# A change to a kernel

A Trainium2 kernel in raw Bass. Each change is traced through the code before it is run; then its result is given, and at the end why.

## The inputs

From the reference program:

~~~python
kernel_name = 'mk_flamingo_gated_d4_seqx_r8_4550b6'
~~~

The reference program's inputs, by name, type and shape:

~~~text
x: float32 [64, 64, 128]
ctx_1024: float32 [64, 64, 128]
fside_Bx16xSxS2_0: float32 [64, 16, 64, 64]
fside_SxS2_0: float32 [64, 64]
mask_Bx1xSxS2_ik1: int32 [64, 1, 64, 64]
mask_BxS2_bf0: bool [64, 64]
g_xattn: float32 [4]
g_ffn: float32 [4]
L0_xattn_Wq: float32 [128, 128]
L0_xattn_bq: float32 [128]
L0_xattn_Wk: float32 [128, 128]
L0_xattn_bk: float32 [128]
L0_xattn_Wv: float32 [128, 128]
L0_xattn_bv: float32 [128]
L0_xattn_Wo: float32 [128, 128]
L0_xattn_bo: float32 [128]
L0_ffn_Wg: float32 [128, 16]
L0_ffn_w1: float32 [16, 128, 512]
L0_ffn_w2: float32 [16, 512, 128]
L1_xattn_Wq: float32 [128, 128]
L1_xattn_bq: float32 [128]
L1_xattn_Wk: float32 [128, 128]
L1_xattn_bk: float32 [128]
L1_xattn_Wv: float32 [128, 128]
L1_xattn_bv: float32 [128]
L1_xattn_Wo: float32 [128, 128]
L1_xattn_bo: float32 [128]
L1_ffn_W_fc: float32 [512, 128]
L1_ffn_ln_w: float32 [512]
L1_ffn_ln_b: float32 [512]
L1_ffn_W_proj: float32 [128, 512]
L2_xattn_W: float32 [128, 128]
L2_xattn_b: float32 [128]
L2_ffn_gate_w: float32 [128, 8]
L2_ffn_gate_b: float32 [8]
L2_ffn_w1: float32 [8, 128, 512]
L2_ffn_b1: float32 [8, 512]
L2_ffn_w2: float32 [8, 512, 128]
L2_ffn_b2: float32 [8, 128]
L2_ffn_ln_g: float32 [128]
L2_ffn_ln_b: float32 [128]
L3_xattn_Wq: float32 [128, 512]
L3_xattn_Wkv: float32 [128, 1024]
L3_xattn_null_kv: float32 [2, 64]
L3_xattn_ln_q_g: float32 [512]
L3_xattn_ln_q_b: float32 [512]
L3_xattn_ln_out_g: float32 [512]
L3_xattn_ln_out_b: float32 [512]
L3_xattn_Wout: float32 [512, 128]
L3_ffn_Wr: float32 [128, 8]
L3_ffn_W1: float32 [8, 128, 512]
L3_ffn_W3: float32 [8, 128, 512]
L3_ffn_W2: float32 [8, 512, 128]
~~~

## The kernel

This version passes the check below. Parts that the changes do not touch are left out, as marked.

~~~python
from contextlib import ExitStack
import concourse.bass as bass
from concourse import mybir
F32 = mybir.dt.float32
BF16 = mybir.dt.bfloat16
I32 = mybir.dt.int32
U32 = mybir.dt.uint32
U8 = mybir.dt.uint8
ALU = mybir.AluOpType
ACT = mybir.ActivationFunctionType
AX = mybir.AxisListType
P = 128
B, S, D = 64, 64, 128
T = B * S
NT = T // P
H16, DH = 16, 8
HALF = H16 // 2
LN_EPS = 1e-5
UNROLL = 8
CHUNK = 256
MAX_SLOTS = 40 * CHUNK
L2_STRIDE = T + CHUNK
ROW = D + 4
# ... lines 24 to 30 left out
        sb = self.sb
# ... lines 32 to 34 left out
        self.rstd = sb("rstd", [P, NT])
        self.nmr = sb("nmr", [P, NT])
        self.ctxT = sb("ctxT", [P, T])
        self.ident = sb("ident", [P, P])
        self.ones = sb("ones", [1, P])
        self.gates = sb("gates", [P, 8])
        self.tables = {}
        for layer, slots, top in (("l0", T, 1), ("l2", 8 * L2_STRIDE + CHUNK, 2), ("l3", MAX_SLOTS, 2)):
            self.tables[layer, "in"] = nc.dram_tensor(f"{layer}_rows_in", (slots, ROW), F32).ap()
            self.tables[layer, "out"] = nc.dram_tensor(f"{layer}_rows_out", (top * T, D), F32).ap()
    def sb(self, name, shape, dt=F32):
        return self.ctx.enter_context(self.nc.sbuf_tensor(name, shape, dt))
# ... lines 47 to 56 left out
    def sb(self, name, shape, dt=F32):
        return self.ctx.enter_context(self.nc.sbuf_tensor(f"{self.name}_{name}", shape, dt))
    def ps(self, name, shape, dt=F32):
# ... lines 60 to 63 left out
def reused(eng, sem, value):
    if not isinstance(value, int) or value > 0:
        eng.wait_ge(sem, value)
# ... lines 67 to 73 left out
        turned = [ph.ps(f"turned{k}", [P, G * P]) for k in range(2)]
        x_in, g_in, ctx_in = ph.sem("x_in"), ph.sem("g_in"), [ph.sem("ctx_in0"), ph.sem("ctx_in1")]
        filled, ident_done = ph.sem("filled"), ph.sem("ident_done")
        turned_ready, ctxT_done = ph.sem("turned_ready"), ph.sem("ctxT_done")
        summed, gates_done = ph.sem("summed"), ph.sem("gates_done")
# ... lines 79 to 121 left out
def statistics(nc, ph, core, name=""):
# ... lines 123 to 129 left out
        V = nc.vector
# ... lines 131 to 135 left out
        V.scalar_tensor_tensor(out=gap[:, :], in0=gap[:, :], scalar=0.25, in1=gap[:, :], op0=ALU.mult, op1=ALU.mult).then_inc(stepped, 1)
# ... lines 137 to 151 left out
        V.scalar_tensor_tensor(out=core.nmr[:, :], in0=core.mean[:, :], scalar=-1.0, in1=core.rstd[:, :], op0=ALU.mult, op1=ALU.mult
                               ).then_inc(nmr_ready, 1)
        dve.wait_ge(nmr_ready, 1)
    return on_vector, nmr_ready
def attention16(nc, core, name, gate, w_dram, b_dram, neg_steps, side=None, fills=(), routing=None):
    G = 4
    HG = H16 // G
    R = P // G
    SIDE = 4
    with Phase(nc, name) as ph:
        w = ph.sb("w", [P, 4, D])
        bias = ph.sb("bias", [P, 3])
        bo = ph.sb("bo", [P, D])
        shift = ph.sb("shift", [P, D])
        which = ph.sb("which", [P, H16])
        own = ph.sb("own", [P, HG])
        xn = ph.sb("xn", [P, 2, D])
        xnT = ph.sb("xnT", [P, P])
# ... lines 170 to 182 left out
        ps_t = ph.ps("ps_t", [P, HALF, P])
        ps_a = ph.ps("ps_a", [P, 512])
        ps_b = ph.ps("ps_b", [P, 512])
        ps_x, ps_q, ps_k, ps_v = ps_a[:, 0:P], ps_a[:, 0:P], ps_a[:, P:2 * P], ps_a[:, 2 * P:4 * P]
        ps_o, ps_oT, ps_y = ps_b[:, 0:18 * HALF], ps_b[:, 2 * P:3 * P], ps_b[:, 3 * P:4 * P]
# ... lines 188 to 198 left out
        ps_l = ps_b[:, 18 * HALF:18 * HALF + 64]
        turned_tile = ps_t[:, 0:4, :].rearrange("p j k -> p (j k)")
        if routing is not None:
            r, wg_dram, cap, route_gate = routing
# ... lines 203 to 207 left out
        for table in fills:
            blocks = table.rearrange("(n p a) d -> n p a d", p=P, a=FILL)
            fill_parts += [(blocks[n, :, :, :], table.shape[1]) for n in range(table.shape[0] // P // FILL)]
        block = ph.ctx.enter_context(nc.Block())
        def is_tile(t):
# ... lines 213 to 219 stand in the diff
                sp.dma_start(w[:, k, :], w_dram[k]).then_inc(s["w_in"], 16)
            for k in range(3):
                sp.dma_start(bias[:, k:k + 1], b_dram[k].rearrange("(r a) -> r a", a=1)).then_inc(s["b_in"], 16)
# ... lines 223 to 242 left out
        def _(pool):
# ... lines 244 to 252 left out
            for h in range(2):
                rows = slice(64 * h, 64 * h + 64)
# ... lines 255 to 271 left out
            def shifted(t):
                if not is_tile(t):
                    return
                pool.wait_ge(s["shift_gated"], 1)
                pool.wait_ge(s["xn_ready"], t + 1)
                pool.tensor_tensor(core.x[:, t, :], core.x[:, t, :], shift[:, :], ALU.add).then_inc(s["x_shifted"], 1)
            if routing is not None:
                router.prepare(pool)
            for i in range(-5, LAST):
                side_add(i + 3)
                spread(i + 4)
                shifted(i + 4)
# ... lines 284 to 292 stand in the diff
        def _(pe):
            pe.wait_ge(s["w_in"], 64)
# ... lines 295 to 298 left out
            def turn_x(t):
                if not is_tile(t):
                    return
                pe.wait_ge(s["xn_ready"], t + 1)
                reused(pe, s["k_ready"], t)
                reused(pe, s["v_ready"], 2 * min(t - 2, NT))
                nc.tensor.transpose(ps_x, xn[:, t % 2, :], core.ident[:, :]).then_inc(s["xnT_ps"], 1)
# ... lines 306 to 319 left out
            def scores(t):
# ... lines 321 to 325 left out
                for g in range(G):
                    rows = slice(R * g, R * g + R)
# ... lines 328 to 360 left out
                nc.tensor.transpose(ps_oT, o[:, :], core.ident[:, :]).then_inc(s["oT_ps"], 1)
# ... lines 362 to 365 left out
                nc.tensor.matmul(ps_y, oT[:, :], w[:, 3, :], start=True, stop=True).then_inc(s["y_ps"], 1)
            def route_scores(t):
                if quad(t - 4) < 0 and quad(t - 5) < 0:
                    return
                if is_tile(t):
                    pe.wait_ge(s["oT_ready"], t + 1)
                else:
                    pe.wait_ge(s["x_ready"], NT)
                router.logits(pe, quad(t - 4), ps_l)
                router.positions(pe, quad(t - 5), ps_l)
# ... lines 376 to 395 left out
            def normalised(t):
                if not is_tile(t):
                    return
                reused(act, s["xnT_ps"], t - 1)
                nc.scalar.activation(xn[:, t % 2, :], core.x[:, t, :], ACT.Identity, scale=core.rstd[:, t:t + 1], bias=core.nmr[:, t:t + 1]
                                     ).then_inc(s["xn_ready"], 1)
            def turned_x(t):
                if not is_tile(t):
                    return
                act.wait_ge(s["xnT_ps"], t + 1)
                reused(act, s["q_ready"], t)
                nc.scalar.copy(xnT[:, :], ps_x).then_inc(s["xnT_ready"], 1)
# ... lines 408 to 427 left out
            def turned(t):
                if not is_tile(t):
                    return
                for k in range(2):
                    act.wait_ge(s["pT_ps"], 2 * t + k + 1)
                    reused(act, s["o_ps"], t)
                    nc.scalar.copy(pT[:, 4 * k:4 * k + 4, :], ps_t[:, 4 * k:4 * k + 4, :]).then_inc(s["pT_ready"], 1)
# ... lines 435 to 462 left out
            V.tensor_tensor(shift[:, :], ps_y, bo[:, :], ALU.add).then_inc(s["shift_ready"], 1)
# ... lines 464 to 504 left out
            def residual(t):
                if not is_tile(t):
                    return
                dve.wait_ge(s["x_shifted"], t + 1)
                dve.wait_ge(s["y_ps"], t + 1)
                V.scalar_tensor_tensor(out=core.x[:, t, :], in0=ps_y, scalar=core.gates[:, gate:gate + 1],
                                       in1=core.x[:, t, :], op0=ALU.mult, op1=ALU.add).then_inc(s["x_ready"], 1)
# ... lines 512 to 542 left out
        core = Core(nc, ctx)
# ... lines 544 to 568 left out
        self.top, self.experts = top, experts
        self.rows_in, self.rows_out = core.tables[layer, "in"], core.tables[layer, "out"]
        self.slot = ph.sb("slot", [P, top, NT], U32)
# ... lines 572 to 575 left out
class Router:
    QUAD = 4
    def __init__(self, nc, ph, core, r, wg_dram, stride, bg_dram=None, cap=None, clamp=None):
        self.nc, self.core, self.r = nc, core, r
        self.wg_dram, self.bg_dram, self.stride, self.cap, self.clamp = wg_dram, bg_dram, stride, cap, clamp
        E, top, Q = r.experts, r.top, self.QUAD
        sb = lambda name, shape, dt=F32: ph.sb(f"rt_{name}", shape, dt)
        self.wg, self.bg = sb("wg", [P, E]), sb("bg", [P, E])
        self.rows = sb("rows", [P, NT, top, ROW])
# ... lines 585 to 587 left out
        self.before, self.ones = sb("before", [P, P]), sb("ones", [P, P])
        self.small = [sb(f"small{k}", [P, Q]) for k in range(6)]
        self.rstd, self.nmr = sb("rstd", [P, NT]), sb("nmr", [P, NT])
# ... lines 591 to 604 left out
            self.counted, self.used, self.ends = sb("count", [P, E]), sb("used", [P, E]), [sb(f"ends{k}", [P, E]) for k in range(2)]
# ... lines 606 to 619 left out
    def load(self, sp):
        sp.dma_start(self.wg[:, :], self.wg_dram).then_inc(self.s["wg_in"], 16)
        if self.bg_dram is not None:
            sp.dma_start(self.bg[:, :], self.bg_dram.rearrange("(a n) -> a n", a=1).broadcast_to([P, self.r.experts])
                         ).then_inc(self.s["wg_in"], 16)
    def prepare(self, pool):
        s, E, top = self.s, self.r.experts, self.r.top
# ... lines 627 to 643 left out
            pool.tensor_copy(self.starts[:, :], self.starts_i[:, :]).then_inc(s["filled"], 1)
        pool.tensor_copy(self.rows[:, :, :, D], self.token_i[:, :, :]).then_inc(s["ids_ready"], 1)
# ... lines 646 to 652 left out
        V, core, at = self.nc.vector, self.core, self.tiles(q)
# ... lines 654 to 660 left out
        V.scalar_tensor_tensor(out=gap, in0=gap, scalar=0.25, in1=gap, op0=ALU.mult, op1=ALU.mult).then_inc(self.s["step"], 1)
# ... lines 662 to 670 left out
        V.scalar_tensor_tensor(out=self.nmr[:, at], in0=mean, scalar=-0.5, in1=self.rstd[:, at], op0=ALU.mult, op1=ALU.mult
                               ).then_inc(self.s["stats_ready"], 1)
    def statistics_on_pool(self, pool, q, summed):
        if not self.is_quad(q):
            return
        s, core, at = self.s, self.core, self.tiles(q)
        gap, spread, mean, veps, half, _ = (ap[:, :] for ap in self.small)
# ... lines 678 to 695 left out
        pool.tensor_tensor(self.nmr[:, at], mean, self.rstd[:, at], ALU.mult).then_inc(s["stats_ready"], 1)
# ... lines 697 to 703 left out
    def normalise(self, act, q):
        if not self.is_quad(q):
            return
        act.wait_ge(self.s["stats_ready"], q + 1)
        top = self.r.top
# ... lines 709 to 714 stand in the diff
        pe.wait_ge(self.s["rows_ready"], (q + 1) * self.QUAD)
        reused(pe, self.s["turned_ready"], q)
        for g in range(self.QUAD):
            last = self.nc.tensor.transpose(ps[:, g * P:(g + 1) * P], self.rows[:, q * self.QUAD + g, 0, 0:D], self.core.ident[:, :])
        last.then_inc(self.s["turned_ps"], 1)
    def turned(self, act, q, ps):
        if not self.is_quad(q):
            return
        act.wait_ge(self.s["turned_ps"], q + 1)
        reused(act, self.s["lg_ps"], q)
        self.nc.scalar.copy(self.xT[:, :], ps[:, 0:self.QUAD * P]).then_inc(self.s["turned_ready"], 1)
    def logits(self, pe, q, ps):
# ... lines 727 to 736 left out
    def read(self, dve, q, ps):
        if not self.is_quad(q):
            return
        V, E, at, s = self.nc.vector, self.r.experts, self.tiles(q), self.s
# ... lines 741 to 746 left out
        if self.bg_dram is not None:
            read = V.tensor_tensor(lg, src, self.over_tokens(self.bg[:, :]), ALU.add)
        elif self.clamp is not None:
            read = V.tensor_scalar(lg, src, self.clamp, -self.clamp, ALU.min, ALU.max)
        else:
            read = V.tensor_copy(lg, src)
        read.then_inc(s["lg_read"], 1)
    def choose(self, dve, q):
        if not self.is_quad(q):
            return
        V, E, at, s = self.nc.vector, self.r.experts, self.tiles(q), self.s
# ... lines 758 to 791 left out
    def count(self, dve, q):
        if not self.is_quad(q):
            return
        V, s = self.nc.vector, self.s
# ... lines 796 to 800 left out
    def slots(self, dve, q, ps):
        if not self.is_quad(q):
            return
        V, E, Q, at, s = self.nc.vector, self.r.experts, self.QUAD, self.tiles(q), self.s
# ... lines 805 to 808 left out
        V.tensor_tensor(self.spot[:, :, :], pos, self.over_tokens(self.base[:, :]), ALU.add).then_inc(s["pos_read"], 1)
# ... lines 810 to 812 left out
        top = self.r.top
# ... lines 814 to 816 left out
        V.tensor_copy(self.r.slot[:, :, at], self.spot_of[:, :, :]).then_inc(s["slots_ready"], 1)
        dve.wait_ge(s["slots_ready"], q + 1)
    def scatter(self, pool, q):
# ... lines 820 to 825 left out
        for k in range(r.top):
            for t in range(q * self.QUAD, (q + 1) * self.QUAD):
                pool.indirect_dma_start(
# ... lines 829 to 834 stand in the diff
        pe.wait_ge(self.s["seen_ready"], NT // self.QUAD + 1)
        pe.wait_ge(self.s["pos_read"], NT // self.QUAD)
# ... lines 837 to 839 left out
        V, E, NC, s, r = self.nc.vector, self.r.experts, MAX_SLOTS // CHUNK, self.s, self.r
# ... lines 841 to 877 left out
    def exponents(self, act, temp):
        act.wait_ge(self.s["gap_ready"], 1)
        self.nc.scalar.activation(self.wsum[:, :], self.wsum[:, :], ACT.Exp, scale=1.0 / temp).then_inc(self.s["exp_ready"], 1)
# ... lines 881 to 887 left out
        V = self.nc.vector
# ... lines 889 to 892 left out
    def gaps(self, dve):
        self.nc.vector.tensor_tensor(self.wsum[:, :], self.best[:, 1, :], self.best[:, 0, :], ALU.subtract).then_inc(self.s["gap_ready"], 1)
    def weights(self, dve, sum_eps, gate):
        V, w = self.nc.vector, self.r.weight
        dve.wait_ge(self.s["exp_ready"], 1)
        self._step(dve, V.tensor_scalar(w[:, 0, :], self.wsum[:, :], 1.0, sum_eps, ALU.add, ALU.add))
        self._step(dve, V.reciprocal(w[:, 0, :], w[:, 0, :]))
        if gate is not None:
            self._step(dve, V.tensor_scalar(w[:, 0, :], w[:, 0, :], self.core.gates[:, gate:gate + 1], None, ALU.mult))
        self._step(dve, V.tensor_tensor(w[:, 1, :], self.wsum[:, :], w[:, 0, :], ALU.mult))
def route(nc, core, name, r, gate, wg_dram, cap, bg_dram=None, temp=1.0, sum_eps=0.0, clamp=None):
    E, top = r.experts, r.top
# ... lines 905 to 923 left out
        before = ph.sb("before", [P, P])
        ones = ph.sb("ones", [P, P])
        total = ph.sb("total", [P, NT])
        ps_x = [ph.ps(f"ps_x{k}", [P, G * P]) for k in range(2)]
        ps_l = ph.ps("ps_l", [P, 512])
# ... lines 929 to 949 left out
            pool.memset(ones[:, :], 1.0).then_inc(sems["filled"], 1)
            pool.iota(iota_i[:, :], [[1, E]], base=0, channel_multiplier=0).then_inc(sems["filled"], 1)
            if cap is None:
                pool.iota(starts_i[:, :], [[CHUNK, NC]], base=0, channel_multiplier=0).then_inc(sems["filled"], 1)
            pool.iota(token_i[:, :], [[P, NT]], base=0, channel_multiplier=1).then_inc(sems["filled"], 1)
            pool.memset(xn_all[:, :, D + 1:ROW], 0.0).then_inc(sems["filled"], 1)
            pool.wait_ge(sems["filled"], 5 if cap is None else 4)
# ... lines 957 to 964 left out
                    pool.wait_ge(sems["scattered"], 16 * NT * k)
# ... lines 966 to 977 left out
            def turn(c):
                pe.wait_ge(sems["xn_ready"], G * (c + 1))
                reused(pe, sems["xT_ready"], c - 1)
                for g in range(G):
                    last = nc.tensor.transpose(ps_x[c % 2][:, g * P:(g + 1) * P], xn_all[:, c * G + g, 0:D], core.ident[:, :])
                last.then_inc(sems["xT_ps"], 1)
            def logits(c):
                pe.wait_ge(sems["xT_ready"], c + 1)
                for g in range(G):
                    t = c * G + g
                    last = nc.tensor.matmul(ps_l[:, t * E:(t + 1) * E], xT[:, c % 2, g * P:(g + 1) * P], wg[:, :], start=True, stop=True)
                last.then_inc(sems["l_ps"], 1)
# ... lines 990 to 1118 left out
def experts(nc, core, name, r, sets, inner, w1_dram, w2_dram, act_func, w3_dram=None, b1_dram=None, b2_dram=None, dynamic=False):
    F = w1_dram.shape[2]
    FC = F // P
    A = CHUNK // P
    BUFS = 4 if inner == 1 else 2
    STEP = BUFS * inner
    ROWS = 4 if STEP % 4 == 0 else 5
# ... lines 1126 to 1195 left out
            def turn(u, c):
                pe.wait_ge(rows_in[c % ROWS], u * (16 * (STEP // ROWS)) + 16 * (c // ROWS + 1))
                reused(pe, xT_ready, u * STEP + c)
                for a in range(A):
                    last = nc.tensor.transpose(ps_x[:, a * P:(a + 1) * P], rows[:, c % ROWS, a, 0:D], core.ident[:, :])
                last.then_inc(xT_ps, 1)
# ... lines 1202 to 1367 left out
def ternary_ffn(nc, core, name, gate, wfcT_dram, wprojT_dram, ln_w, ln_b):
    F = wfcT_dram.shape[1]
# ... lines 1370 to 1445 left out
            def turn_x(t, k):
                pe.wait_ge(s["xn_ready"], t + 1)
                reused(pe, s["xnT_ready"], t - 1)
                nc.tensor.transpose(ps_x[k][:, :], xn[:, k, :], core.ident[:, :]).then_inc(s["xnT_ps"], 1)
# ... lines 1450 to 1477 left out
            def turned_x(t, k):
                act.wait_ge(s["xnT_ps"], t + 1)
                reused(act, s["h_ps"], t - 1)
                nc.scalar.copy(xnT[:, k, :], ps_x[k][:, :]).then_inc(s["xnT_ready"], 1)
# ... lines 1482 to 1542 left out
            def residual(t, k):
                dve.wait_ge(s["y_ps"], t + 1)
                V.scalar_tensor_tensor(out=core.x[:, t, :], in0=ps_y[k][:, :], scalar=core.gates[:, gate:gate + 1],
                                       in1=core.x[:, t, :], op0=ALU.mult, op1=ALU.add).then_inc(s["x_ready"], 1)
                dve.wait_ge(s["x_ready"], t + 1)
                dve.wait_ge(s["w_in"], 64)
                V.bn_stats(core.bn[:, t, :], core.x[:, t, :]).then_inc(s["summed"], 1)
# ... lines 1550 to 1555 left out
def attention1(nc, core, name, gate, wT_dram, b_dram, ctx_dram, pad_dram, r, gate_w, gate_b, temp):
# ... lines 1557 to 1559 left out
    with Phase(nc, name) as ph:
# ... lines 1561 to 1623 left out
            def turn_x(c):
                if not is_step(c):
                    return
                pe.wait_ge(s["xn_ready"], c * G + G)
                reused(pe, s["xnT_ready"], c)
                for g in range(G):
                    last = nc.tensor.transpose(ps_x[:, g * P:(g + 1) * P], xn[:, c * G + g, :], core.ident[:, :])
                last.then_inc(s["xnT_ps"], 1)
# ... lines 1632 to 1680 left out
            def turned_x(c):
                if not is_step(c):
                    return
                act.wait_ge(s["xnT_ps"], c + 1)
                reused(act, s["p_ps"], c)
                nc.scalar.copy(xnT[:, :], ps_x[:, :]).then_inc(s["xnT_ready"], 1)
# ... lines 1687 to 1701 left out
            def turned(c):
                if not is_step(c):
                    return
                act.wait_ge(s["pT_ps"], c + 1)
                reused(act, s["o_ps"], c)
                nc.scalar.copy(pT[:, :], ps_t[:, :]).then_inc(s["pT_ready"], 1)
# ... lines 1708 to 1716 left out
        def _(dve):
# ... lines 1718 to 1743 left out
            def residual(c):
# ... lines 1745 to 1760 left out
            for i in range(-3, NSTEP + 3):
# ... lines 1762 to 1768 left out
                router.read(dve, i - 2, ps_l)
                router.choose(dve, i - 2)
                router.count(dve, i - 2)
# ... lines 1772 to 1783 stand in the diff
        wqT = ph.sb("wqT", [P, J, P])
        wqq = ph.sb("wqq", [P, P])
        wqg = ph.sb("wqg", [P, I])
        wkv = ph.sb("wkv", [P, 2 * I])
        wout = ph.sb("wout", [P, J, D])
        w_log = ph.sb("w_log", [P, J, D])
        w_out = ph.sb("w_out", [P, J, D])
        lq = ph.sb("lq", [P, 2, I])
# ... lines 1792 to 1794 left out
        shift = ph.sb("shift", [P, D])
# ... lines 1796 to 1810 stand in the diff
        nmk0 = ph.sb("nmk0", [P, H])
        nmk = ph.sb("nmk", [P, H])
        kc = ph.sb("kc", [P, I + H])
# ... lines 1814 to 1821 left out
        rq = ph.sb("rq", [P, 2, J])
# ... lines 1823 to 1831 stand in the diff
        ps_o = ph.ps("ps_o", [P, 2, 512])
        ps_ym = ph.ps("ps_ym", [P, 512])
        ps_x, ps_y, ps_m = ps_q[:, 0:P], ps_ym[:, 0:D], ps_ym[:, D:2 * D]
# ... lines 1835 to 1848 stand in the diff
        def _(sp):
            def load(dst, src):
                sp.dma_start(dst, src).then_inc(s["w_in"], 16)
# ... lines 1852 to 1855 left out
            load(wout[:, :, :], wout_dram.rearrange("(j p) d -> p j d", p=P))
            load(wkv[:, :], wkv_dram)
            load(lq[:, 1, :], lnq_b.rearrange("(a n) -> a n", a=1).broadcast_to([P, I]))
# ... lines 1859 to 1864 stand in the diff
            pool.memset(ones[:, :], 1.0).then_inc(s["filled"], 1)
            pool.memset(v[:, :, HD:E1], 1.0).then_inc(s["filled"], 1)
            pool.wait_ge(s["w_in"], 16 * W_DMAS)
# ... lines 1868 to 1883 stand in the diff
                pool.wait_ge(s["rk_ready"], t + 1)
                reused(pool, s["o_ps"], t - 1)
                pool.tensor_tensor(cms[:, t % 2, :, :, :], cmb[:, :, :, :], rk[:, :, :].unsqueeze(3).broadcast_to([P, 2, J, E1]), ALU.mult
                                   ).then_inc(s["cms_ready"], 1)
            def query_centred(t):
                if not is_tile(t):
# ... lines 1890 to 1904 stand in the diff
                pool.wait_ge(s["ek_ready"], t + 1)
                reused(pool, s["cmb_ready"], t)
                en = ek[:, I:I + H].rearrange("p (j b) -> p b j", b=2)
                pool.tensor_tensor(nvt[:, :, :, :], en.unsqueeze(3).broadcast_to([P, 2, J, E1]),
                                   nv[:, :].unsqueeze(1).unsqueeze(1).broadcast_to([P, 2, J, E1]), ALU.mult).then_inc(s["nvt_ready"], 1)
            def shifted(t):
                if not is_tile(t):
# ... lines 1912 to 1928 stand in the diff
            pe.wait_ge(s["wq_centred"], 1)
            for j in range(J):
                last = nc.tensor.transpose(ps_t[:, j * P:(j + 1) * P], wqg[:, j * P:(j + 1) * P], core.ident[:, :])
# ... lines 1932 to 1943 left out
            pe.wait_ge(s["wqq_ready"], 1)
            pe.wait_ge(s["wqg_ready"], 1)
            def turn_x(t):
# ... lines 1947 to 1954 stand in the diff
                reused(pe, s["v_ready"], t)
# ... lines 1956 to 1958 left out
                last.then_inc(s["k_ps"], 1)
# ... lines 1960 to 1969 stand in the diff
                pe.wait_ge(s["kc_ready"], 2 * t + 1)
                nc.tensor.matmul(ps_kv[:, :], core.ctxT[:, t * P:(t + 1) * P], wkv[:, I:2 * I], start=True, stop=True).then_inc(s["v_ps"], 1)
            def turn_keys(t):
                if not is_tile(t):
# ... lines 1974 to 1979 stand in the diff
            def turn_outputs(t):
# ... lines 1981 to 2010 left out
            def outputs(t):
# ... lines 2012 to 2016 left out
                for j in range(J):
                    for h in range(2):
                        for b in range(2):
                            rows = slice(64 * h, 64 * h + 64)
                            last = nc.tensor.matmul(o_view[64 * b:64 * b + 64, h, j, :], qT[rows, j, b, :], cms[rows, t % 2, b, j, :], start=True, stop=True)
                last.then_inc(s["o_ps"], 1)
            def project_out(t):
# ... lines 2024 to 2045 stand in the diff
            act.wait_ge(s["wqT_ps"], 1)
            nc.scalar.copy(wqT[:, :, :].rearrange("p j d -> p (j d)"), ps_t[:, :]).then_inc(s["wqT_ready"], 1)
            act.wait_ge(nmr_ready, 1)
            act.wait_ge(s["filled"], 3)
# ... lines 2050 to 2065 stand in the diff
                act.wait_ge(s["kS_ps"], t + 1)
                reused(act, s["cm_ps"], t)
                nc.scalar.copy(kS[:, :], ps_t[:, :]).then_inc(s["kS_ready"], 1)
# ... lines 2069 to 2080 left out
            def values(t):
                if not is_tile(t):
                    return
# ... lines 2084 to 2096 stand in the diff
                act.wait_ge(s["qc_ready"], t + 1)
                reused(act, s["qT_ps"], t)
                nc.scalar.activation(pq[:, :], qc[:, :, :].rearrange("p h d -> p (h d)"), ACT.Exp).then_inc(s["pq_ready"], 1)
            def key_exponents(t):
                if not is_tile(t):
                    return
                act.wait_ge(s["kc_ready"], 2 * t + 2)
# ... lines 2104 to 2125 stand in the diff
            V.tensor_scalar(nnk[:, :], nk[:, :], -1.0, None, ALU.mult).then_inc(s["nnk_ready"], 1)
            V.memset(nv[:, HD:E1], 1.0).then_inc(s["nv_scaled"], 1)
            dve.wait_ge(s["wq_mean"], 1)
# ... lines 2129 to 2135 stand in the diff
            dve.wait_ge(s["logged"], 1)
            dve.wait_ge(s["colsum_ps"], 1)
            V.scalar_tensor_tensor(out=w_out[:, :, :], in0=ps_kv[:, 0:D].unsqueeze(1).broadcast_to([P, J, D]), scalar=-1.0 / I, in1=w_log[:, :, :],
# ... lines 2139 to 2147 left out
            def key_centred(t):
# ... lines 2149 to 2154 left out
                V.tensor_tensor(kc[:, 0:I].rearrange("p (c k) -> p c k", k=S), ps_kv[:, :].rearrange("p (c k) -> p c k", k=S),
                                nmk[:, :].unsqueeze(2).broadcast_to([P, H, S]), ALU.add).then_inc(s["kc_ready"], 1)
                V.tensor_scalar(kc[:, I:I + H], nmk[:, :], nk[:, :], None, ALU.add).then_inc(s["kc_ready"], 1)
            def query_squares(t):
# ... lines 2159 to 2171 stand in the diff
                dve.wait_ge(s["cm_ps"], t + 1)
# ... lines 2173 to 2176 left out
            def key_denominators(t):
                if not is_tile(t):
# ... lines 2179 to 2190 stand in the diff
                dve.wait_ge(s["o_ps"], t + 1)
                V.reciprocal(rq[:, :, :], o_view[:, :, :, HD]).then_inc(s["rq_ready"], 1)
# ... lines 2193 to 2204 left out
            def output_mean(t):
# ... lines 2206 to 2208 left out
                V.bn_aggr(mo[:, t, :], bo[:, :]).then_inc(s["mo_ready"], 1)
            def output_variance(t):
# ... lines 2211 to 2251 stand in the diff
        side = ph.sb("side_mask", [P, S])
        neg_in = ph.sem("neg_in")
        halved = ph.sem("halved")
        def dma(sp):
            for b in range(2):
                rows = slice(64 * b, 64 * b + 64)
# ... lines 2258 to 2276 left out
    with Phase(nc, "l2f") as ph:
# ... lines 2278 to 2283 left out
                b1_dram=a["L2_ffn_b1"], b2_dram=a["L2_ffn_b2"], dynamic=True)
# ... lines 2285 to 2297 stand in the diff
    "fside_Bx16xSxS2_0": lambda a: a.transpose(0, 2, 1, 3),
    "mask_BxS2_bf0": lambda a: a.reshape(-1, 2, a.shape[1]).transpose(1, 0, 2).reshape(2, -1),
# ... lines 2300 to 2332 left out
~~~

## The check

Each version is built for the chip and then run in the instruction-level simulator with its race detector on. The run must end, and the outputs must be finite and agree with the reference within bounds. A version can fail by a data race, a semaphore race, a deadlock, NaN or inf, wrong values, a read of memory that it has not written, or a refusal by the build. The simulator fills memory that was never written with NaN and refuses most reads of bytes that still belong to an earlier tile. The race detector takes semaphore waits and drains, with what follows from them, as order. Queue order serves between TensorE's matmuls and transposes, except in the row-tile case below; on another engine it does not order a compute instruction's write after an earlier compute instruction's read, whatever the distance. It also counts as data races, when nothing orders them, two engines on one PSUM bank and 32-partition quadrant, reads included; two matmuls from different row tiles of one tiling mode into one bank and quadrant; and two Pool instructions in which different Q7 cores both read or both write the same 16 partitions, the cores being counted from each operand's start partition. A wait on an engine's compute instruction covers its earlier compute instructions. Most reads of SBUF or PSUM bytes last written under another tensor's name are refused, padding included.

## Change 1, to the kernel above

~~~diff
--- before.py
+++ after.py
@@ -213,7 +213,7 @@
             return 0 <= t < NT
         def quad(t):
             return t // 4 if t % 4 == 3 else -1
-        LAST = NT if routing is None else NT + 6
+        LAST = NT if routing is None else NT + 9
         @block.sync
         def _(sp):
             for k in range(4):
@@ -284,9 +284,9 @@
                 if routing is not None:
                     router.statistics_on_pool(pool, quad(i - 1), s["summed"])
                     router.normalise_on_pool(pool, quad(i - 1))
-                    if quad(i - 6) == 0:
+                    if i == 9:
                         pool.wait_ge(own_filled, 16 * own_parts)
-                    router.scatter(pool, quad(i - 6))
+                    router.scatter_tile(pool, i - 9)
             if routing is not None:
                 router.scattered(pool)
         @block.tensor
@@ -709,6 +709,12 @@
         for t in range(q * self.QUAD, (q + 1) * self.QUAD):
             self.nc.scalar.activation(self.rows[:, t, :, 0:D], self.core.x[:, t, :].unsqueeze(1).broadcast_to([P, top, D]), ACT.Identity,
                                       scale=self.rstd[:, t:t + 1], bias=self.nmr[:, t:t + 1]).then_inc(self.s["rows_ready"], 1)
+    def normalise_tile(self, act, t):
+        if not 0 <= t < NT:
+            return
+        act.wait_ge(self.s["stats_ready"], t // self.QUAD + 1)
+        self.nc.scalar.activation(self.rows[:, t, :, 0:D], self.core.x[:, t, :].unsqueeze(1).broadcast_to([P, self.r.top, D]), ACT.Identity,
+                                  scale=self.rstd[:, t:t + 1], bias=self.nmr[:, t:t + 1]).then_inc(self.s["rows_ready"], 1)
     def turn(self, pe, q, ps):
         if not self.is_quad(q):
             return
@@ -829,6 +835,18 @@
                     out=r.rows_in, out_offset=bass.IndirectOffsetOnAxis(ap=r.slot[:, k, t:t + 1], axis=0),
                     in_=self.rows[:, t, k, :], in_offset=None, bounds_check=r.rows_in.shape[0] - 1, oob_is_err=False
                 ).then_inc(s["scattered"], 16)
+    def scatter_tile(self, pool, t):
+        if not 0 <= t < NT:
+            return
+        r, s = self.r, self.s
+        pool.wait_ge(s["ids_ready"], 2)
+        pool.wait_ge(s["rows_ready"], t + 1)
+        pool.wait_ge(s["slots_ready"], t // self.QUAD + 1)
+        for k in range(r.top):
+            pool.indirect_dma_start(
+                out=r.rows_in, out_offset=bass.IndirectOffsetOnAxis(ap=r.slot[:, k, t:t + 1], axis=0),
+                in_=self.rows[:, t, k, :], in_offset=None, bounds_check=r.rows_in.shape[0] - 1, oob_is_err=False
+            ).then_inc(s["scattered"], 16)
     def scattered(self, pool):
         pool.wait_ge(self.s["scattered"], 16 * NT * self.r.top)
     def totals(self, pe, ps):
@@ -1772,12 +1790,13 @@
             router.gaps(dve)
             router.allot(dve, ps_l[:, 256:512])
             router.weights(dve, 0.0, None)
-def linear_attention(nc, core, name, gate, wq_dram, wkv_dram, null_kv, lnq_g, lnq_b, lno_g, lno_b, wout_dram):
+def linear_attention(nc, core, name, gate, wq_dram, wkv_dram, null_kv, lnq_g, lnq_b, lno_g, lno_b, wout_dram, r, wr_dram, cap, route_gate):
     HD = 64
     H = 8
     I = H * HD
     J = I // P
     E1 = HD + 1
+    AHEAD = 4
     with Phase(nc, name) as ph:
         wq = ph.sb("wq", [P, I])
         wqm = ph.sb("wqm", [P, 2])
@@ -1796,15 +1815,14 @@
         nk = ph.sb("nk", [P, 1])
         nnk = ph.sb("nnk", [P, 1])
         nv = ph.sb("nv", [P, E1])
-        half = ph.sb("half", [P, 1])
-        xn = ph.sb("xn", [P, 3, D])
-        xnT = ph.sb("xnT", [P, P])
+        half = ph.sb("half", [P, 2])
+        xn = ph.sb("xn", [P, 4, D])
+        xnT = ph.sb("xnT", [P, 3, P])
         xm = ph.sb("xm", [P, D])
         qsq = ph.sb("qsq", [P, NT])
-        ve = ph.sb("ve", [P, NT])
-        rs = ph.sb("rs", [P, NT])
-        qs = ph.sb("qs", [P, I])
-        qb = ph.sb("qb", [P, H, HD])
+        var = ph.sb("var", [P, NT + AHEAD, 2])
+        root = ph.sb("root", [P, NT + AHEAD, 2])
+        qb = ph.sb("qb", [P, 2, H, HD])
         nmq = ph.sb("nmq", [P, H])
         qc = ph.sb("qc", [P, H, HD])
         pq = ph.sb("pq", [P, I])
@@ -1823,9 +1841,6 @@
         o1 = ph.sb("o1", [P, 2, I])
         bo = ph.sb("bo", [P, 6])
         mo = ph.sb("mo", [P, NT, 2])
-        vo = ph.sb("vo", [P, NT])
-        ro = ph.sb("ro", [P, NT])
-        rg = ph.sb("rg", [P, NT])
         oT = ph.sb("oT", [P, I])
         ps_q, ps_kv, ps_t = (ph.ps(n, [P, I]) for n in ("ps_q", "ps_kv", "ps_t"))
         ps_cm = ph.ps("ps_cm", [P, 2, 512])
@@ -1835,14 +1850,18 @@
         cm_view = ps_cm[:, :, 0:J * E1].rearrange("p b (j e) -> p b j e", e=E1)
         o_view = ps_o[:, :, 0:J * E1].rearrange("p h (j e) -> p h j e", e=E1)
         s = {n: ph.sem(n) for n in (
-            "w_in filled wq_summed wq_mean wq_centred wqT_ps wqT_ready wqq_ps wqq_ready wqg_ready logged colsum_ps folded nv_scaled "
+            "w_in filled wout_gated wq_summed wq_mean wq_centred wqT_ps wqT_ready wqq_ps wqq_ready wqg_ready logged colsum_ps folded nv_scaled "
             "shift_ps shift_ready nnk_ready "
-            "xn_ready x_shifted xnT_ps xnT_ready q_ps m_ps qsq_ready ve_ready rs_ready qs_ready qb_ready mq_ready qc_ready pq_ready qT_ps qT_ready "
+            "xn_ready x_shifted xnT_ps xnT_ready q_ps m_ps qsq_ready ve_ready roots_ready qb_ready mq_ready qc_ready pq_ready qT_ps qT_ready "
             "k_ps mk0_ready mk_ready kc_ready ek_ready kS_ps kS_ready v_ps v_ready nvt_ready cm_ps cmb_ready rk_ready cms_ready "
-            "o_ps rq_ready o1_ready bo_ready mo_ready vo_ready ro_ready rg_ready oT_ps oT_ready y_ps x_ready summed").split()}
+            "o_ps rq_ready o1_ready bo_ready mo_ready vo_ready oT_ps oT_ready y_ps x_ready summed").split()}
         root_on_vector, nmr_ready = statistics(nc, ph, core)
         block = ph.ctx.enter_context(nc.Block())
         W_DMAS = 11
+        router = Router(nc, ph, core, r, wr_dram, cap, cap=cap, clamp=1e4)
+        ps_l = ps_ym[:, 2 * D:2 * D + 64]
+        def quad(t):
+            return t // 4 if t % 4 == 3 else -1
         def is_tile(t):
             return 0 <= t < NT
         @block.sync
@@ -1859,6 +1878,7 @@
             for b in range(2):
                 load(nk[64 * b:64 * b + 64, :], null_kv[0:1, :].rearrange("a d -> d a"))
                 load(nv[64 * b:64 * b + 64, 0:HD], null_kv[1:2, :].broadcast_to([64, HD]))
+            router.load(sp)
         @block.gpsimd
         def _(pool):
             pool.memset(half[:, :], -0.5).then_inc(s["filled"], 1)
@@ -1868,16 +1888,15 @@
             pool.wait_ge(s["filled"], 3)
             pool.wait_ge(s["nv_scaled"], 2)
             pool.wait_ge(s["shift_ready"], 1)
-            def output_root(t):
-                if not is_tile(t):
-                    return
-                pool.wait_ge(s["vo_ready"], t + 1)
-                pool.tensor_tensor(ro[:, t:t + 1], vo[:, t:t + 1], half[:, :], ALU.pow).then_inc(s["ro_ready"], 1)
-            def query_root(t):
-                if not is_tile(t):
-                    return
-                pool.wait_ge(s["ve_ready"], t + 1)
-                pool.tensor_tensor(rs[:, t:t + 1], ve[:, t:t + 1], half[:, :], ALU.pow).then_inc(s["rs_ready"], 1)
+            def roots(t):
+                if not -AHEAD <= t < NT:
+                    return
+                if is_tile(t + AHEAD):
+                    pool.wait_ge(s["ve_ready"], t + AHEAD + 1)
+                if is_tile(t):
+                    pool.wait_ge(s["vo_ready"], t + 1)
+                own = slice(0 if is_tile(t + AHEAD) else 1, 2 if is_tile(t) else 1)
+                pool.tensor_tensor(root[:, t + AHEAD, own], var[:, t + AHEAD, own], half[:, own], ALU.pow).then_inc(s["roots_ready"], 1)
             def key_norm(t):
                 if not is_tile(t):
                     return
@@ -1890,15 +1909,8 @@
                     return
                 pool.wait_ge(s["mq_ready"], t + 1)
                 reused(pool, s["pq_ready"], t)
-                pool.tensor_tensor(qc[:, :, :], qb[:, :, :], nmq[:, :].unsqueeze(2).broadcast_to([P, H, HD]), ALU.add
+                pool.tensor_tensor(qc[:, :, :], qb[:, t % 2, :, :], nmq[:, :].unsqueeze(2).broadcast_to([P, H, HD]), ALU.add
                                    ).then_inc(s["qc_ready"], 1)
-            def query_offset(t):
-                if not is_tile(t):
-                    return
-                pool.wait_ge(s["qs_ready"], t + 1)
-                reused(pool, s["mq_ready"], t)
-                reused(pool, s["qc_ready"], t)
-                pool.tensor_tensor(qb[:, :, :].rearrange("p h d -> p (h d)"), qs[:, :], lq[:, 1, :], ALU.add).then_inc(s["qb_ready"], 1)
             def null_values(t):
                 if not is_tile(t):
                     return
@@ -1912,17 +1924,19 @@
                     return
                 pool.wait_ge(s["xn_ready"], t + 1)
                 pool.tensor_tensor(core.x[:, t, :], core.x[:, t, :], shift[:, :], ALU.add).then_inc(s["x_shifted"], 1)
-            for i in range(-5, NT + 1):
-                output_root(i)
-                query_root(i + 3)
-                key_norm(i + 2)
+            router.prepare(pool)
+            for i in range(-6, NT + 11):
                 query_centred(i + 2)
+                key_norm(i + 1)
+                router.scatter_tile(pool, i - 11)
+                roots(i)
+                shifted(i + 4)
                 null_values(i + 3)
-                query_offset(i + 3)
-                shifted(i + 4)
+            router.scattered(pool)
         @block.tensor
         def _(pe):
             pe.wait_ge(s["w_in"], 16 * W_DMAS)
+            pe.wait_ge(s["wout_gated"], 1)
             for j in range(J):
                 last = nc.tensor.matmul(ps_ym[:, 0:D], lob[:, j:j + 1].broadcast_to([P, P]), wout[:, j, :], start=(j == 0), stop=(j == J - 1))
             last.then_inc(s["shift_ps"], 1)
@@ -1947,8 +1961,8 @@
                 if not is_tile(t):
                     return
                 pe.wait_ge(s["xn_ready"], t + 1)
-                reused(pe, s["qs_ready"], t)
-                nc.tensor.transpose(ps_x, xn[:, t % 3, :], core.ident[:, :]).then_inc(s["xnT_ps"], 1)
+                reused(pe, s["qb_ready"], t - 1)
+                nc.tensor.transpose(ps_x, xn[:, t % 4, :], core.ident[:, :]).then_inc(s["xnT_ps"], 1)
             def keys(t):
                 if not is_tile(t):
                     return
@@ -1960,10 +1974,18 @@
             def queries(t):
                 if not is_tile(t):
                     return
+                pe.wait_ge(s["xnT_ready"], min(t + 2, NT))
+                reused(pe, s["qb_ready"], t)
+                nc.tensor.matmul(ps_q[:, :], xnT[:, t % 3, :], wqg[:, :], start=True, stop=True).then_inc(s["q_ps"], 1)
+            def query_forms(t):
+                if not is_tile(t):
+                    return
                 pe.wait_ge(s["xnT_ready"], t + 1)
-                nc.tensor.matmul(ps_q[:, :], xnT[:, :], wqg[:, :], start=True, stop=True).then_inc(s["q_ps"], 1)
-                reused(pe, s["x_ready"], t - 4)
-                nc.tensor.matmul(ps_m, xnT[:, :], wqq[:, :], start=True, stop=True).then_inc(s["m_ps"], 1)
+                reused(pe, s["qsq_ready"], t)
+                reused(pe, s["x_ready"], t - 5)
+                reused(pe, router.s["lg_read"], (t - 10) // 4)
+                reused(pe, router.s["pos_read"], (t - 11) // 4)
+                nc.tensor.matmul(ps_m, xnT[:, t % 3, :], wqq[:, :], start=True, stop=True).then_inc(s["m_ps"], 1)
             def values(t):
                 if not is_tile(t):
                     return
@@ -1974,6 +1996,7 @@
                     return
                 pe.wait_ge(s["ek_ready"], t + 1)
                 reused(pe, s["qT_ready"], t - 1)
+                reused(pe, router.s["turned_ready"], (t - 7) // 4)
                 for j in range(J):
                     last = nc.tensor.transpose(ps_t[:, j * P:(j + 1) * P], ek[:, j * P:(j + 1) * P], core.ident[:, :])
                 last.then_inc(s["kS_ps"], 1)
@@ -2024,22 +2047,40 @@
                 if not is_tile(t):
                     return
                 pe.wait_ge(s["oT_ready"], t + 1)
-                pe.wait_ge(s["qsq_ready"], min(t + 5, NT))
+                pe.wait_ge(s["qsq_ready"], min(t + 6, NT))
                 reused(pe, s["x_ready"], t)
+                reused(pe, router.s["lg_read"], (t - 5) // 4)
+                reused(pe, router.s["pos_read"], (t - 6) // 4)
                 for j in range(J):
                     last = nc.tensor.matmul(ps_y, oT[:, j * P:(j + 1) * P], w_out[:, j, :], start=(j == 0), stop=(j == J - 1))
                 last.then_inc(s["y_ps"], 1)
-            for i in range(-5, NT + 2):
+            def route_scores(i):
+                if quad(i - 6) < 0 and quad(i - 7) < 0:
+                    return
+                pe.wait_ge(s["qsq_ready"], min(i + 5, NT))
+                pe.wait_ge(s["x_ready"], min(i - 1, NT))
+                router.logits(pe, quad(i - 6), ps_l)
+                router.positions(pe, quad(i - 7), ps_l)
+            def route_turn(i):
+                if quad(i - 5) < 0:
+                    return
+                pe.wait_ge(s["qT_ready"], min(i + 2, NT))
+                pe.wait_ge(s["oT_ready"], min(i, NT))
+                router.turn(pe, quad(i - 5), ps_t)
+            for i in range(-6, NT + 11):
+                query_forms(i + 4)
                 outputs(i)
+                queries(i + 3)
                 turn_keys(i + 2)
                 keys(i + 3)
-                queries(i + 3)
                 turn_outputs(i - 1)
                 keys_values(i + 2)
                 turn_queries(i + 1)
+                route_scores(i)
                 project_out(i - 1)
                 values(i + 3)
-                turn_x(i + 4)
+                turn_x(i + 5)
+                route_turn(i)
         @block.scalar
         def _(act):
             nc.scalar.preload_act_table(ACT.Exp)
@@ -2050,16 +2091,16 @@
             def normalised(t):
                 if not is_tile(t):
                     return
-                reused(act, s["xnT_ps"], t - 2)
-                reused(act, s["qsq_ready"], t - 2)
-                nc.scalar.activation(xn[:, t % 3, :], core.x[:, t, :], ACT.Identity, scale=core.rstd[:, t:t + 1], bias=core.nmr[:, t:t + 1]
+                reused(act, s["xnT_ps"], t - 3)
+                reused(act, s["qsq_ready"], t - 3)
+                nc.scalar.activation(xn[:, t % 4, :], core.x[:, t, :], ACT.Identity, scale=core.rstd[:, t:t + 1], bias=core.nmr[:, t:t + 1]
                                      ).then_inc(s["xn_ready"], 1)
             def turned_x(t):
                 if not is_tile(t):
                     return
                 act.wait_ge(s["xnT_ps"], t + 1)
-                reused(act, s["m_ps"], t)
-                nc.scalar.copy(xnT[:, :], ps_x).then_inc(s["xnT_ready"], 1)
+                reused(act, s["q_ps"], t - 2)
+                nc.scalar.copy(xnT[:, t % 3, :], ps_x).then_inc(s["xnT_ready"], 1)
             def turned_keys(t):
                 if not is_tile(t):
                     return
@@ -2084,13 +2125,6 @@
                 act.wait_ge(s["v_ps"], t + 1)
                 reused(act, s["cm_ps"], t)
                 nc.scalar.activation(v[:, :, 0:HD], ps_kv[:, :].rearrange("p (h d) -> p h d", d=HD), ACT.Copy, scale=8.0).then_inc(s["v_ready"], 1)
-            def query_scaled(t):
-                if not is_tile(t):
-                    return
-                act.wait_ge(s["q_ps"], t + 1)
-                act.wait_ge(s["rs_ready"], t + 1)
-                reused(act, s["qb_ready"], t)
-                nc.scalar.activation(qs[:, :], ps_q[:, :], ACT.Copy, scale=rs[:, t:t + 1]).then_inc(s["qs_ready"], 1)
             def query_exponents(t):
                 if not is_tile(t):
                     return
@@ -2104,22 +2138,26 @@
                 reused(act, s["kS_ps"], t)
                 reused(act, s["nvt_ready"], t)
                 nc.scalar.activation(ek[:, :], kc[:, :], ACT.Exp).then_inc(s["ek_ready"], 1)
-            for i in range(-5, NT + 1):
+            for i in range(-6, NT + 11):
                 turned_keys(i + 2)
                 query_exponents(i + 1)
-                normalised(i + 5)
+                normalised(i + 6)
                 turned_outputs(i - 1)
                 key_exponents(i + 3)
                 turned_queries(i + 1)
-                query_scaled(i + 3)
                 values(i + 3)
-                turned_x(i + 4)
+                turned_x(i + 5)
+                router.turned(act, quad(i - 5), ps_t)
+                router.normalise_tile(act, i - 4)
+            router.exponents(act, 1.0)
         @block.vector
         def _(dve):
             V = nc.vector
             root_on_vector(dve)
             dve.wait_ge(s["w_in"], 16 * W_DMAS)
+            V.tensor_scalar(wout[:, :, :], wout[:, :, :], core.gates[:, gate:gate + 1], None, ALU.mult).then_inc(s["wout_gated"], 1)
             V.tensor_reduce(wqm[:, 0:1], wq[:, :], AX.X, ALU.add).then_inc(s["wq_summed"], 1)
+            dve.wait_ge(s["wout_gated"], 1)
             V.tensor_tensor(w_log[:, :, :], wout[:, :, :], log[:, :].unsqueeze(2).broadcast_to([P, J, D]), ALU.mult).then_inc(s["logged"], 1)
             dve.wait_ge(s["wq_summed"], 1)
             V.tensor_scalar(wqm[:, 1:2], wqm[:, 0:1], 1.0 / I, None, ALU.mult).then_inc(s["wq_mean"], 1)
@@ -2129,7 +2167,7 @@
             V.tensor_scalar(wqg[:, :], wq[:, :], wqm[:, 1:2], None, ALU.subtract).then_inc(s["wq_centred"], 1)
             V.tensor_scalar(nv[:, 0:HD], nv[:, 0:HD], 8.0, None, ALU.mult).then_inc(s["nv_scaled"], 1)
             dve.wait_ge(s["shift_ps"], 1)
-            V.tensor_scalar(shift[:, :], ps_ym[:, 0:D], core.gates[:, gate:gate + 1], None, ALU.mult).then_inc(s["shift_ready"], 1)
+            V.tensor_copy(shift[:, :], ps_ym[:, 0:D]).then_inc(s["shift_ready"], 1)
             dve.wait_ge(s["wq_centred"], 1)
             dve.wait_ge(s["wqT_ps"], 1)
             V.tensor_tensor(wqg[:, :], wqg[:, :], lq[:, 0, :], ALU.mult).then_inc(s["wqg_ready"], 1)
@@ -2159,13 +2197,13 @@
                 if not is_tile(t):
                     return
                 dve.wait_ge(s["m_ps"], t + 1)
-                V.tensor_tensor_reduce(out=xm[:, :], in0=xn[:, t % 3, :], in1=ps_m, scale=1.0, scalar=0.0, op0=ALU.mult, op1=ALU.add,
+                V.tensor_tensor_reduce(out=xm[:, :], in0=xn[:, t % 4, :], in1=ps_m, scale=1.0, scalar=0.0, op0=ALU.mult, op1=ALU.add,
                                        accum_out=qsq[:, t:t + 1]).then_inc(s["qsq_ready"], 1)
             def query_variance(t):
                 if not is_tile(t):
                     return
                 dve.wait_ge(s["qsq_ready"], t + 1)
-                V.tensor_scalar(ve[:, t:t + 1], qsq[:, t:t + 1], 0.0, LN_EPS, ALU.max, ALU.add).then_inc(s["ve_ready"], 1)
+                V.tensor_scalar(var[:, t, 0:1], qsq[:, t:t + 1], 0.0, LN_EPS, ALU.max, ALU.add).then_inc(s["ve_ready"], 1)
             def combined(t):
                 if not is_tile(t):
                     return
@@ -2179,12 +2217,20 @@
                     return
                 dve.wait_ge(s["cmb_ready"], t + 1)
                 V.reciprocal(rk[:, :, :], cmb[:, :, :, HD]).then_inc(s["rk_ready"], 1)
+            def query_offset(t):
+                if not is_tile(t):
+                    return
+                dve.wait_ge(s["q_ps"], t + 1)
+                dve.wait_ge(s["roots_ready"], t + 1)
+                reused(dve, s["qc_ready"], t - 1)
+                V.scalar_tensor_tensor(out=qb[:, t % 2, :, :].rearrange("p h d -> p (h d)"), in0=ps_q[:, :], scalar=root[:, t, 0:1],
+                                       in1=lq[:, 1, :], op0=ALU.mult, op1=ALU.add).then_inc(s["qb_ready"], 1)
             def query_maximum(t):
                 if not is_tile(t):
                     return
                 dve.wait_ge(s["qb_ready"], t + 1)
                 reused(dve, s["qc_ready"], t)
-                V.tensor_reduce(nmq[:, :], qb[:, :, :], AX.X, ALU.max, negate=True).then_inc(s["mq_ready"], 1)
+                V.tensor_reduce(nmq[:, :], qb[:, t % 2, :, :], AX.X, ALU.max, negate=True).then_inc(s["mq_ready"], 1)
             def query_denominators(t):
                 if not is_tile(t):
                     return
@@ -2211,41 +2257,43 @@
                 if not is_tile(t):
                     return
                 dve.wait_ge(s["mo_ready"], t + 1)
-                V.tensor_scalar(vo[:, t:t + 1], mo[:, t, 1:2], LN_EPS, None, ALU.add).then_inc(s["vo_ready"], 1)
-            def output_gate(t):
-                if not is_tile(t):
-                    return
-                dve.wait_ge(s["ro_ready"], t + 1)
-                V.tensor_scalar(rg[:, t:t + 1], ro[:, t:t + 1], core.gates[:, gate:gate + 1], None, ALU.mult).then_inc(s["rg_ready"], 1)
+                V.tensor_scalar(var[:, t + AHEAD, 1:2], mo[:, t, 1:2], LN_EPS, None, ALU.add).then_inc(s["vo_ready"], 1)
             def residual(t):
                 if not is_tile(t):
                     return
                 dve.wait_ge(s["y_ps"], t + 1)
-                dve.wait_ge(s["rg_ready"], t + 1)
+                dve.wait_ge(s["roots_ready"], t + AHEAD + 1)
                 dve.wait_ge(s["x_shifted"], t + 1)
-                V.scalar_tensor_tensor(out=core.x[:, t, :], in0=ps_y, scalar=rg[:, t:t + 1], in1=core.x[:, t, :],
+                V.scalar_tensor_tensor(out=core.x[:, t, :], in0=ps_y, scalar=root[:, t + AHEAD, 1:2], in1=core.x[:, t, :],
                                        op0=ALU.mult, op1=ALU.add).then_inc(s["x_ready"], 1)
             def summed(t):
                 if not is_tile(t):
                     return
                 dve.wait_ge(s["x_ready"], t + 1)
                 V.bn_stats(core.bn[:, t, :], core.x[:, t, :]).then_inc(s["summed"], 1)
-            for i in range(-5, NT + 1):
+            for i in range(-6, NT + 11):
+                query_maximum(i + 2)
+                query_squares(i + 4)
                 query_denominators(i)
-                output_gate(i - 1)
+                query_variance(i + 4)
                 outputs(i)
                 key_maximum(i + 3)
                 output_moments(i)
                 key_centred(i + 3)
-                query_squares(i + 3)
                 output_mean(i)
+                query_offset(i + 3)
+                output_variance(i)
                 combined(i + 2)
-                query_variance(i + 3)
-                output_variance(i)
+                residual(i - 1)
+                router.read(dve, quad(i - 6), ps_l)
+                router.slots(dve, quad(i - 7), ps_l)
                 key_denominators(i + 2)
-                query_maximum(i + 2)
-                residual(i - 1)
                 summed(i - 1)
+                router.statistics(dve, quad(i - 1), s["summed"])
+                router.choose(dve, quad(i - 6))
+                router.count(dve, quad(i - 6))
+            router.gaps(dve)
+            router.weights(dve, 1e-12, route_gate)
 def build_rest(nc, core, a, stop):
     def neg_of_side(ph, neg, ready):
         pad = ph.sb("pad", [P, NT, S], U8)
@@ -2285,13 +2333,13 @@
         combine(nc, core, "l2c", r, norm=(a["L2_ffn_ln_g"], a["L2_ffn_ln_b"]), gate=6)
     if stop <= 6:
         return
-    linear_attention(nc, core, "l3a", 3, a["L3_xattn_Wq"], a["L3_xattn_Wkv"], a["L3_xattn_null_kv"], a["L3_xattn_ln_q_g"],
-                     a["L3_xattn_ln_q_b"], a["L3_xattn_ln_out_g"], a["L3_xattn_ln_out_b"], a["L3_xattn_Wout"])
-    if stop <= 7:
-        return
     with Phase(nc, "l3f") as ph:
         r = Routing(ph, core, "l3", 2, 8)
-        route(nc, core, "l3r", r, 7, a["L3_ffn_Wr"], cap=-(-T * 2 * 5 // (8 * 4)), sum_eps=1e-12, clamp=1e4)
+        linear_attention(nc, core, "l3a", 3, a["L3_xattn_Wq"], a["L3_xattn_Wkv"], a["L3_xattn_null_kv"], a["L3_xattn_ln_q_g"],
+                         a["L3_xattn_ln_q_b"], a["L3_xattn_ln_out_g"], a["L3_xattn_ln_out_b"], a["L3_xattn_Wout"],
+                         r, a["L3_ffn_Wr"], -(-T * 2 * 5 // (8 * 4)), 7)
+        if stop <= 7:
+            return
         experts(nc, core, "l3e", r, 8, MAX_SLOTS // CHUNK // 8, a["L3_ffn_W1"], a["L3_ffn_W2"], ACT.Silu, w3_dram=a["L3_ffn_W3"])
         combine(nc, core, "l3c", r)
 LAYOUT = {
~~~

### Trace

1. The hunks in the diff's order.
   - `attention16`: `LAST` becomes NT + 9. The scatter goes tile by tile at `i - 9`, and the fill wait moves to `i == 9`.
   - `Router`: `normalise_tile` and `scatter_tile` are added.
   - `linear_attention` sizes: new parameters; `xn` has 4 slots, `xnT` 3, `qb` 2; `var` and `root` are [P, 36, 2]; `ps_l` is columns 256 to 319 of `ps_ym`.
   - Setup: `wout` is gated in place, and the gate leaves `shift` and the output root.
   - Pool: `roots` replaces two roots, `query_offset` goes, `key_norm` moves to i + 1, scatters are added.
   - PE: `query_forms` is split from `queries`; `route_scores` and `route_turn` are added.
   - ACT: `query_scaled` goes; `turned` and `normalise_tile` are added.
   - DVE: `query_offset` arrives, the order changes, routing is added.
   - `build_rest`: the phase "l3f" now encloses the attention.

2. `attention16`. The old quad scatter ran at i = 4q + 9; the new one places tile 4q at i = 4q + 9 and tile 31 at i = 40. The loop's last trip is NT + 8 = 40, so all 32 tiles go out. `own_filled` was waited for at i - 6 = 3, which is i = 9, before tile 0. Longer loops call `quad` with values up to 8 or 9; the printed router methods return through `is_quad`. Each scatter waits `slots_ready` at t // 4 + 1, which follows that quad's logits and hence all its rows.

3. `xnT` and `ps_q`. On PE, iteration i runs `query_forms(i+4)`, `queries(i+3)`, later `turn_x(i+5)`. Could `turn_x(1)` overwrite `ps_x` before ACT has copied tile 0, given `reused(qb_ready, 0)` waits for nothing? At i = -4 `query_forms(0)` comes first and waits `xnT_ready` 1. At i = 10, `turn_x(15)` waits `qb_ready` 14, so `query_offset(13)` has read the bank. `queries(13)` waits `xnT_ready` 15, so tile 14, the latest transposed, is out. At the end the `min` with NT caps it at 32. `turned_x(t)` waits `q_ps` t - 2, which is `queries(t-3)`, and `query_forms(t-3)` ran before that on the in-order PE. The three slots hold.

4. `xn` and `qb`. `normalised(t)` waits for the transpose and the square of tile t - 4, the former user of its slot. `query_offset(t)` waits `qc_ready` t - 1, so `query_centred(t-2)` has read the slot; that instruction itself waited for `query_maximum(t-2)`. Both readers are covered.

5. Roots. `roots(-4)` is increment 1 and handles `var[:, 0, 0:1]`, written by `query_variance(0)`. For t = -4 to -1 `own` is 0:1, for 0 to 27 it is 0:2, for 28 to 31 it is 1:2, so no unwritten column is read. `query_offset(t)` waits t + 1, meaning `roots(t-4)`; `residual(t)` waits t + 5, meaning `roots(t)`. Is there a cycle at i = 10? `query_offset(13)` needs `roots(9)`, issued in Pool's trip 9. `roots(10)` needs `query_variance(14)` and `output_variance(10)`, both before `residual(9)` on DVE and neither behind `roots(10)`. No cycle arises there.

6. Bank `ps_ym` holds `ps_y`, `ps_m` and `ps_l`, so PE writes against DVE reads must be ordered by bank, as the PSUM page of the Trainium skill demands. `query_forms(i+4)` waits `qsq_ready` i + 4, `x_ready` i - 1, `lg_read` (i - 6) // 4 and `pos_read` (i - 7) // 4. At i = 10 the former logits, quad 0 at i = 9, need `lg_read` 1, and (10 - 6) // 4 = 1. At i = 11 positions of quad 0, from i = 10, need (11 - 7) // 4 = 1. Both match.

7. At i = 9 `route_scores` issues the logits of quad 0 and `project_out(8)` follows into the same bank, waiting only `lg_read` (8 - 5) // 4 = 0. Can DVE read the logits during that matmul? On DVE, `read` stands after `residual(8)`, which waits `y_ps` 9, so the matmul is complete first. The same holds for `slots` at i = 10. `project_out` itself waits `qsq_ready` i + 5, covering this trip's `query_squares`, and `x_ready` i - 1. After i = 32 no `project_out` remains; `route_scores` then waits `x_ready` and `qsq_ready` 32. The bodies of `logits` and `positions`, which would order one against the other quad's reads in that tail, are left out.

8. `ps_t`. `route_turn` runs last in trip i = 4q + 8, waiting `qT_ready` i + 2 and `oT_ready` i, the latest users of the bank. The next user is `turn_keys(i+3)`, whose wait `(t - 7) // 4` at t = 4q + 11 gives q + 1. For q = 5 that is t = 31, still inside; for q = 6 at i = 32 `turn_outputs(31)` is already issued and waited for, and q = 7 waits `turned_ready` 7.

9. Routing schedule. Statistics of quad q come in DVE trip 4q + 4, ACT rows in trips 4q + 4 to 4q + 7, the turn at 4q + 8, logits 4q + 9, slots 4q + 10, scatters 4q + 11 to 4q + 14. For q = 7 the last scatter is at i = 42, the loop's last trip. Each stage waits only on earlier trips, or on instructions ahead of it in the same trip, so no cycle shows. `key_norm(i+1)` needs `rk_ready` from DVE trip i - 1, and `outputs(i+1)` uses it one trip later.

10. Setup. `wout` is scaled after `w_in`, and PE and `w_log` both wait `wout_gated`. `w_log`, `colsum` and `shift` then carry the gate once, and `root` replaces `rg`: the algebra is unchanged. The `shift` copy reads `ps_ym` before `wqg_ready`, which PE awaits before its loop, so `query_forms(0)` cannot meet it. The combined query instruction has one PSUM input and computes root times q plus the offset, as before.

11. Space and routing values. PSUM stays at three banks, two pairs and one: eight. The router's largest tensor is 32 x 2 x 132 x 4 = 33,792 bytes per partition, beside buffers of a few KiB each. The cap is 4096 x 10 / 32 = 1280, and 8 x 1280 = 10,240 = `MAX_SLOTS`, matching five chunks per expert. How the router drops tokens over the cap with two choices, and who fills the unused rows, stands in left-out lines.

12. No printed line gives a race, a cycle or an unwritten read. The riskiest new access is the `ps_l` read beside `project_out`, closed by `dve.wait_ge(s["y_ps"], t + 1)` in `residual` ahead of it. Residual doubt lies in the capped two-choice routing, which would show as wrong values. The forecast is a pass.

Verdict before the run: it passes the check (chance of passing: 75 in 100).

### Result

The version passed the check. It also gave the right result on a Trainium2 chip.

## Why change 1 passed

A near version failed with a data race:

~~~text
PsumBankConflict: PSUM bank conflict (core 0): PE WRITE(l3a_ps_ym) and the earlier DVE READ(l3a_ps_ym) both use PSUM bank 7, partitions 0-31, and nothing orders them: the earlier instruction is DVE instruction #1881 and engine PE is only synchronized with DVE instructions through #1880.
[cut]
~~~

From that version to this one:

~~~diff
--- before.py
+++ after.py
@@ -1976,4 +1976,5 @@
                     return
                 pe.wait_ge(s["xnT_ready"], min(t + 2, NT))
+                reused(pe, s["qb_ready"], t)
                 nc.tensor.matmul(ps_q[:, :], xnT[:, t % 3, :], wqg[:, :], start=True, stop=True).then_inc(s["q_ps"], 1)
             def query_forms(t):
@@ -1981,4 +1982,5 @@
                     return
                 pe.wait_ge(s["xnT_ready"], t + 1)
+                reused(pe, s["qsq_ready"], t)
                 reused(pe, s["x_ready"], t - 5)
                 reused(pe, router.s["lg_read"], (t - 10) // 4)
~~~

The place most easily broken is `ps_m` at the start. In PE trip -3, `query_forms(1)` writes `ps_m`, which lies in `ps_ym`, while DVE's `query_squares(0)` from trip -4 may still be reading it. There `reused(pe, s["x_ready"], t - 5)` has -4 and waits for nothing, as do the router waits. `turn_x(1)` waited for no `qb_ready`. What holds is `reused(pe, s["qsq_ready"], t)`, which asks for 1.

Without that line the near version drew a conflict of a PE write with an earlier DVE read of `l3a_ps_ym`, PE being synchronized one DVE instruction short. The message does not name the tiles; tiles 1 and 0 are likely, since `query_squares(0)` opens the DVE loop's work. From tile 2 on, `turn_x` of the previous trip waits `qb_ready` t - 1, and `query_offset` follows the needed `query_squares` on DVE.

The other added line, `reused(pe, s["qb_ready"], t)`, guards `ps_q`. It repeats what `turn_x` waited for until `queries(31)`, which has no `turn_x(32)` before it; its need there alone is not run.

The rule, two engines on one PSUM bank and 32-partition quadrant need an order, comes from the message and the Trainium skill's PSUM page.

The trace in hindsight. Step 6 came nearest: it lists `qsq_ready` i + 4 among the waits of `query_forms(i+4)` and names the bank rule. It then tests only i = 10 and 11, where `x_ready` already covers the square, so the trip that needs the line, i = -3, was not run. Step 12 names the `ps_l` read as riskiest; the run shows only that the near version broke on `ps_ym`.

Step 7's tail and step 11's dropped tokens and unused rows rested on left-out lines; the pass settles both for the check, and the right result on the chip settles the values there.

To carry over. When a PE write into a shared PSUM bank is moved earlier in a pipelined loop, run the first trips, where `reused` counts are zero or negative, and the last, where a guarding neighbour has ended; name the wait that still covers the previous reader.
